# Rescheduling of the row-max path and of the attention LayerNorm across Pool, ScalarE, TensorE and the SP queue

A Trainium2 kernel in raw Bass, reviewed for correctness before it was run.

## The reference

~~~python
import numpy as np
import jax
import jax.numpy as jnp
def _softmax(x, axis=-1):
    return jax.nn.softmax(x, axis=axis)
def _gelu(x):
    return jax.nn.gelu(x, approximate=True)
def _silu(x):
    return jax.nn.silu(x)
def _sigmoid(x):
    return jax.nn.sigmoid(x)
def _layernorm(x, axis=-1, eps=1e-05):
    m = jnp.mean(x, axis=axis, keepdims=True)
    v = jnp.var(x, axis=axis, keepdims=True)
    return (x - m) / jnp.sqrt(v + eps)
def _scatter_add(tgt, idx, src, axis=0):
    return tgt.at[idx].add(src)
def _segment_sum(src, seg, n):
    return jax.ops.segment_sum(src, seg, n)
kernel_name = 'mk_macaron_d1_jaxref_r8_e16eb8'
def setup_inputs(seed: int=0):
    np.random.seed(seed)
    _w = jnp.asarray
    def _L0_attn_setup():
        import jax, jax.numpy as jnp
        import numpy as np
        B, S, E, H, G = (2, 256, 256, 16, 4)
        D = E // H
        key = jax.random.key(seed)
        ks = jax.random.split(key, 7)
        scale = 1.0 / np.sqrt(E)
        x = jax.random.normal(ks[0], (B, S, E), dtype=jnp.float32)
        Wq = jax.random.normal(ks[1], (H, E, D), dtype=jnp.float32) * scale
        bq = jax.random.normal(ks[2], (H, D), dtype=jnp.float32) * 0.02
        Wk = jax.random.normal(ks[3], (G, E, D), dtype=jnp.float32) * scale
        bk = jax.random.normal(ks[4], (G, D), dtype=jnp.float32) * 0.02
        Wv = jax.random.normal(ks[5], (G, E, D), dtype=jnp.float32) * scale
        bv = jax.random.normal(ks[6], (G, D), dtype=jnp.float32) * 0.02
        return {'x': x, 'Wq': Wq, 'bq': bq, 'Wk': Wk, 'bk': bk, 'Wv': Wv, 'bv': bv}
    _L0_attn_in = _L0_attn_setup()
    def _L0_ffn_setup():
        import jax, jax.numpy as jnp
        import numpy as np
        D_MODEL = 256
        D_EXPERT = 1024
        EPS = 1e-08
        def ternary_quant(w):
            scale = jnp.mean(jnp.abs(w)) + EPS
            q = jnp.clip(jnp.round(w / scale), -1.0, 1.0) * scale
            return w + jax.lax.stop_gradient(q - w)
        key = jax.random.key(seed)
        k_x, k_up, k_gate, k_down = jax.random.split(key, 4)
        std_in = 1.0 / np.sqrt(D_MODEL)
        std_exp = 1.0 / np.sqrt(D_EXPERT)
        return {'x': jax.random.normal(k_x, (4, 256, D_MODEL), dtype=jnp.float32), 'W_up': jax.random.normal(k_up, (D_EXPERT, D_MODEL), dtype=jnp.float32) * std_in, 'W_gate': jax.random.normal(k_gate, (D_EXPERT, D_MODEL), dtype=jnp.float32) * std_in, 'W_down': jax.random.normal(k_down, (D_MODEL, D_EXPERT), dtype=jnp.float32) * std_exp}
    _L0_ffn_in = _L0_ffn_setup()
    _d = {'L0_attn_x': _L0_attn_in['x'], 'L0_attn_Wq': _L0_attn_in['Wq'], 'L0_attn_bq': _L0_attn_in['bq'], 'L0_attn_Wk': _L0_attn_in['Wk'], 'L0_attn_bk': _L0_attn_in['bk'], 'L0_attn_Wv': _L0_attn_in['Wv'], 'L0_attn_bv': _L0_attn_in['bv'], 'L0_ffn_W_up': _L0_ffn_in['W_up'], 'L0_ffn_W_gate': _L0_ffn_in['W_gate'], 'L0_ffn_W_down': _L0_ffn_in['W_down']}
    _x0 = _d['L0_attn_x']
    _d['L0_attn_x'] = jax.random.normal(jax.random.fold_in(jax.random.key(seed), 1), (16, 256, 256), dtype=_x0.dtype)
    del _x0
    return _d
def reference(L0_attn_x, L0_attn_Wq, L0_attn_bq, L0_attn_Wk, L0_attn_bk, L0_attn_Wv, L0_attn_bv, L0_ffn_W_up, L0_ffn_W_gate, L0_ffn_W_down):
    def _L0_attn_ref(x, Wq, bq, Wk, bk, Wv, bv):
        import jax, jax.numpy as jnp
        import numpy as np
        B, S, E, H, G = (2, 256, 256, 16, 4)
        D = E // H
        h, e, d = Wq.shape
        g = Wk.shape[0]
        per = h // g
        s = x.shape[1]
        q = jnp.einsum('bse,hed->bhsd', x, Wq) + bq[None, :, None, :]
        kg = jnp.einsum('bse,ged->bgsd', x, Wk) + bk[None, :, None, :]
        vg = jnp.einsum('bse,ged->bgsd', x, Wv) + bv[None, :, None, :]
        k = jnp.repeat(kg, per, axis=1)
        v = jnp.repeat(vg, per, axis=1)
        scores = jnp.einsum('bhqd,bhkd->bhqk', q, k) * (1.0 / np.sqrt(d))
        causal = jnp.triu(jnp.ones((s, s), dtype=bool), k=1)
        scores = jnp.where(causal[None, None, :, :], -jnp.inf, scores)
        attn = jax.nn.softmax(scores, axis=-1)
        out = jnp.einsum('bhqk,bhkd->bhqd', attn, v)
        return out.transpose(0, 2, 1, 3).reshape(x.shape[0], s, h * d)
    def _L0_ffn_ref(x, W_up, W_gate, W_down):
        import jax, jax.numpy as jnp
        import numpy as np
        D_MODEL = 256
        D_EXPERT = 1024
        EPS = 1e-08
        def ternary_quant(w):
            scale = jnp.mean(jnp.abs(w)) + EPS
            q = jnp.clip(jnp.round(w / scale), -1.0, 1.0) * scale
            return w + jax.lax.stop_gradient(q - w)
        wu = ternary_quant(W_up)
        wg = ternary_quant(W_gate)
        wd = ternary_quant(W_down)
        up = jnp.einsum('bsd,ed->bse', x, wu)
        gate = jnp.einsum('bsd,ed->bse', x, wg)
        hidden = jax.nn.silu(up) * gate
        return jnp.einsum('bse,de->bsd', hidden, wd)
    x = L0_attn_x
    x = x + 0.5 * _L0_ffn_ref(_layernorm(x, axis=-1), L0_ffn_W_up, L0_ffn_W_gate, L0_ffn_W_down)
    x = x + _L0_attn_ref(_layernorm(x, axis=-1), L0_attn_Wq, L0_attn_bq, L0_attn_Wk, L0_attn_bk, L0_attn_Wv, L0_attn_bv)
    x = x + 0.5 * _L0_ffn_ref(_layernorm(x, axis=-1), L0_ffn_W_up, L0_ffn_W_gate, L0_ffn_W_down)
    return x
_drawn_inputs = setup_inputs
def setup_inputs(seed=0):
    import zlib
    import numpy as np
    out = dict(_drawn_inputs(seed))
    spreads = {}
    factors = {'L0_attn_bq': 8.0, 'L0_attn_bk': 8.0}
    for name, (base, spread) in spreads.items():
        noise = np.random.default_rng([zlib.crc32(name.encode()), seed]).standard_normal(out[name].shape)
        drawn = base * np.exp(spread * noise) if base else spread * noise
        out[name] = jnp.asarray(drawn.astype(out[name].dtype))
    for name, factor in factors.items():
        out[name] = (out[name] * factor).astype(out[name].dtype)
    return out
~~~

## The kernel before

This version passed the check below.

Parts that the change does not touch are left out, as marked.

~~~python
from contextlib import ExitStack
import concourse.bass as bass
from concourse import mybir
P = 128
ALU = mybir.AluOpType
ACT = mybir.ActivationFunctionType
AXX = mybir.AxisListType.X
F32 = mybir.dt.float32
F16 = mybir.dt.float16
U32 = mybir.dt.uint32
I32 = mybir.dt.int32
RMAX = bass.bass_isa.ReduceOp.max
LN_EPS = 1e-5
QUANT_EPS = 1e-8
MASKED = -1e30
QK_BOUND = 2048.0
MAX_UNIT = 4096.0
MAX_UNIT_TWICE = 0x6C006C00
EXPONENT_BITS = 0x7F800000
RSQRT_GUESS = 0x5F3759DF
RSTD_STEPS = 12
BATCHES = [[(0, 0), (0, 1)], [(0, 2)], [(0, 3), (0, 4)], [(0, 5), (0, 6)], [(1, 0), (1, 1)], [(0, 7), (1, 2)],
           [(1, 3), (1, 4)], [(1, 5), (1, 6)], [(1, 7), (2, 0)], [(2, 1), (2, 2)], [(2, 3), (2, 4)], [(2, 5), (2, 6)],
           [(2, 7)]]
def macaron_block(nc, heads, x_in, w_qkv, b_qkv, w_up_t, w_gate_t, w_down_t, out):
    NB, S, D = x_in.shape
    H, G, DH = heads
    HPG = H // G
    F = w_up_t.shape[1]
    ND = D // P
    NE = F // P
    TC = 512
    TT = TC // P
    NC = NB * S // TC
    BC = TC // S
    QT = S // P
    NT = NC * TT
    HH = H // 2
    VW = 32
# ... lines 40 to 42 left out
    q_scr = nc.dram_tensor("q_scratch", (2, 2, DH, H // 2, 2, TC), F16)
    k_scr = nc.dram_tensor("k_scratch", (2, 2, 2, DH, G, TC), F16)
    with ExitStack() as ctx:
        def sb(name, shape, dt=F32):
            return ctx.enter_context(nc.sbuf_tensor(name, shape, dt))
        def sem(name):
            return ctx.enter_context(nc.semaphore(name))
# ... lines 50 to 72 left out
        NB_LN = len(BATCHES)
# ... lines 74 to 102 left out
        bank = [ctx.enter_context(nc.psum_tensor(f"bank{i}", [P, 512], F32)) for i in range(8)]
        U, GT, ACC, TR = bank[0:2], bank[2:4], bank[4:6], bank[6:8]
        SM, ST, PV, MI = bank[0:3], bank[3:5], bank[5], bank[6:8]
        MT = PV[0:2 * QT * HH, S:S + P // 2].bitcast(F16)
        FIRST_MT = ST[0][0:2 * QT * HH, 0:P // 2].bitcast(F16)
        ld_w = [[sem(f"ld_w{m}{half}") for half in range(2)] for m in range(3)]
        ld_x0, ld_x1, ld_xr = sem("ld_x0"), sem("ld_x1"), sem("ld_xr")
        ld_attn = sem("ld_attn")
        const_ready = sem("const_ready")
        pool_self = sem("pool_self")
        abs_ready = sem("abs_ready")
        wsum_ready = sem("wsum_ready")
        dve_self = sem("dve_self")
        tern_ready = sem("tern_ready")
        thr_ready = sem("thr_ready")
        most_ready = sem("most_ready")
        bound_ready = sem("bound_ready")
        attn_w_ready = sem("attn_w_ready")
        ln_stats, ln_mv, ln_rstd = sem("ln_stats"), sem("ln_mv"), sem("ln_rstd")
        xn_ready = sem("xn_ready")
        shift_ready = sem("shift_ready")
        xn_centred = sem("xn_centred")
        tr_ready = sem("tr_ready")
        xnh_ready, xnl_ready = sem("xnh_ready"), sem("xnl_ready")
        xh_ready, xl_ready = sem("xh_ready"), sem("xl_ready")
        u_ready, g_ready = sem("u_ready"), sem("g_ready")
        silu_ready, hid_ready = sem("silu_ready"), sem("hid_ready")
        hh_ready, hl_ready = sem("hh_ready"), sem("hl_ready")
        acc_ready, res_done = sem("acc_ready"), sem("res_done")
        xT_ready = sem("xT_ready")
        qkv_ready = sem("qkv_ready")
        qkv_hi, qkv_lo = sem("qkv_hi"), sem("qkv_lo")
        vT_ready, vtr_ready, val_ready = sem("vT_ready"), sem("vtr_ready"), sem("val_ready")
        scr_written = sem("scr_written")
        st_loaded = [[sem(f"st_loaded{n}{seq}") for seq in range(2)] for n in range(2)]
        sm_ready, sm_done = sem("sm_ready"), sem("sm_done")
        mxhi_ready, mxlo_ready = sem("mxhi_ready"), sem("mxlo_ready")
# ... lines 140 to 148 left out
        N_SCR, N_ST = 4, 4
        def batch_of(q):
            place = (q // NC, q % NC)
            n = [place in batch for batch in BATCHES].index(True)
            return n, TT * BATCHES[n].index(place)
        NG = NB * G
# ... lines 155 to 158 left out
        def _(sp):
            def load_weights(m, w):
                for half in range(2):
                    sp.dma_start(w_raw[:, m, half * F:(half + 1) * F].rearrange("p (t n) -> p t n", n=w.shape[1]),
                                 w.rearrange("(a t p) n -> a p t n", a=2, p=P)[half]).then_inc(ld_w[m][half], 16)
            sp.dma_start(x[:, 0:TT, :], x_dram[:, 0:TT, :]).then_inc(ld_x0, 16)
            sp.dma_start(x[:, TT:2 * TT, :], x_dram[:, TT:2 * TT, :]).then_inc(ld_x1, 16)
            load_weights(0, w_up_t)
            load_weights(1, w_gate_t)
            load_weights(2, w_down_t)
            sp.dma_start(wqkv[:, :, :], w_qkv.rearrange("(t p) n -> p t n", p=P)).then_inc(ld_attn, 16)
            sp.dma_start(b_col[:, :], b_qkv).then_inc(ld_attn, 16)
            sp.dma_start(x[:, 2 * TT:NT, :], x_dram[:, 2 * TT:NT, :]).then_inc(ld_xr, 16)
            def x_parts(n, par):
                if not isinstance(n, int) or n > 1:
                    sp.wait_ge(g_ready, NE * (n - 1))
                    sp.sem_inc(sp_passed)
                for part, source, ready, done in ((xh, xnh, xnh_ready, xh_ready), (xl, xnl, xnl_ready, xl_ready)):
                    sp.wait_ge(ready, n)
                    sp.sem_inc(sp_passed)
                    sp.dma_start_transpose(part[:, par, :, :, :].rearrange("p t d q -> p (t d) q"),
                                           source[:, :, :].rearrange("p t d -> p (t d)")).then_inc(done, 16)
            def write_keys(c, par):
                sp.wait_ge(qkv_lo, 3 * c + 1)
                for twice in range(2):
                    sp.dma_start(k_scr[par, :, twice].rearrange("a d g t -> (d g) a t"),
                                 k_hl[G * DH:P, :, :]).then_inc(scr_written, 16)
            def write_queries(c, par, m):
                sp.wait_ge(qkv_lo, 3 * c + m + 2)
                sp.dma_start(q_scr[par, :, :, :, m].rearrange("a d h t -> (d h) a t"),
                             q_hl[:, :, m, :]).then_inc(scr_written, 16)
            def read_scratch(c, par, seq):
                sp.wait_ge(scr_written, 16 * N_SCR * (c + 1))
                cols, loaded = slice(seq * S, (seq + 1) * S), st_loaded[par][seq]
                for n in range(2):
                    sp.dma_start(q_st[2 * n * DH:(2 * n + 2) * DH, par, seq, :, :],
                                 q_scr[par].rearrange("a d h m t -> (a d) (h m) t")[:, :, cols]).then_inc(loaded, 16)
                sp.dma_start(k_st[0:4 * DH, par, :, cols],
                             k_scr[par].rearrange("a w d g t -> (a w d) g t")[:, :, cols]).then_inc(loaded, 16)
                sp.dma_start(q_st[64:66, par, seq, :, :], q_st[66:68, par, seq, :, :]).then_inc(loaded, 16)
            def load_max(b, k, half):
                par, seq = k // 2 % 2, k % 2
                sp.wait_ge(mx_ready, 2 * b + half + 1)
                for part in range(2):
                    sp.dma_start(q_st[64 + part:65 + part, par, seq, half * HH:(half + 1) * HH, :].rearrange("o h (t q) -> o (h t) q", t=QT),
                                 mx_hl[part * QT * HH:(part + 1) * QT * HH, half, :]).then_inc(mx_loaded[half], 16)
            def attention_pair(pair, last):
                c0 = 2 * pair
                for k in range(4):
                    b, odd = 2 * c0 + k, k % 2
                    c, par = c0 + k // 2, k // 2
                    for g in range(G):
                        if g in (0, 2) and not (last and k == 3):
                            load_max(b + 1, k + 1, g // 2)
                        if not odd and g == 3 and not last:
                            write_keys(c + 2, par)
                        if odd and g == 0 and not last:
                            write_queries(c + 2, par, 0)
                        if odd and g == 1 and not last:
                            write_queries(c + 2, par, 1)
                        if odd and g == 2 and not last:
                            sp.wait_ge(st_ready, 3 * G * b)
                            read_scratch(c + 2, par, 0)
                            sp.wait_ge(st_ready, 3 * G * (b + 1))
                            read_scratch(c + 2, par, 1)
                        if last and k == 2 and g == 2:
                            x_parts(NC, 0)
            x_parts(1, 1)
            for i in range(1, NC // 2):
                x_parts(2 * i, 0)
                x_parts(2 * i + 1, 1)
            sp.wait_ge(const_ready, 3)
            write_keys(0, 0)
            write_queries(0, 0, 0)
# ... lines 233 to 245 left out
            x_parts(NC + 1, 1)
            def store(t0, n):
                sp.wait_ge(res_done, 2 + NT + t0 + n)
                sp.dma_start(out_dram[:, bass.ds(t0, n), :], x[:, bass.ds(t0, n), :]).then_inc(out_done, 16)
            for i in range(NC // 2 - 1):
                for par in range(2):
# ... lines 252 to 254 left out
            for t in range(TT):
                store(TT * (NC - 1) + t, 1)
            sp.wait_ge(out_done, 16 * (NC - 1 + TT))
        @block.gpsimd
        def _(pool):
# ... lines 260 to 273 left out
            step(pool.affine_select(out=mask[:, P:S], in_=mask[:, P:S], compare_op=ALU.is_ge, fill=MASKED,
                                    base=0, pattern=[[-1, P]], channel_multiplier=1))
            def causal(n, par):
                pool.wait_ge(exp_done, 3 * n + 3)
                pool.sem_inc(pool_passed)
# ... lines 279 to 284 left out
            def max_parts(b, half):
                pool.wait_ge(sm_done, 3 * (G * b + 2 * half + 2))
                if b:
                    pool.wait_ge(mxT_ready, 2 * b + half - 1)
                heads = rowmax[:, b % 2, :, half * HH:(half + 1) * HH].rearrange("p t h -> p h t")
                pool.tensor_copy(mx_q[:, half, 0, :, :], heads).then_inc(mxhi_ready, 1)
                pool.wait_ge(mxhi_ready, 2 * b + half + 1)
                pool.tensor_tensor(mx_q[:, half, 1, :, :], heads, mx_q[:, half, 0, :, :],
                                   ALU.subtract).then_inc(mxlo_ready, 1)
            def attention_pair(pair, last):
                c0 = 2 * pair
                for k in range(4):
                    b, odd = 2 * c0 + k, k % 2
                    c = c0 + k // 2
                    for g in range(G):
                        end = last and k == 3
                        if odd and g in (2, 3):
                            add_output(b - 1, g - 2, 3 - g)
                        if g in (0, 2) and not end:
                            max_parts(b + 1, g // 2)
                        if not (end and g == 3):
                            causal(4 * b + g + 1, (g + 1) % 2)
                    if last and k == 3:
                        normed_parts(NC + 1, 2 * NC + 1, TT, xnl_ready, NC)
                    if odd:
                        add_output(b, 0, 0)
                        add_output(b, 1, 1)
            def add_output(b, n, qt):
                pool.wait_ge(onorm_ready, 2 * b + n + 3)
                tile = x[:, 2 * b + qt, :]
                pool.tensor_tensor(tile, tile, o_norm[:, qt, :], ALU.add).then_inc(xadd_done, 1)
            centred = [0]
            def centre_chunk(q, t0, last_read, count):
                n, at = batch_of(q)
                pool.wait_ge(ln_rstd, RSTD_STEPS * (n + 1))
                pool.wait_ge(last_read, count)
                pool.tensor_tensor(xn[:, :, :], x[:, t0:t0 + TT, :], mv[:, n, at:at + TT, 0:1].to_broadcast([P, TT, D]),
                                   ALU.subtract).then_inc(xn_centred, 1)
                centred[0] += 1
            def scale_chunk(q):
                n, at = batch_of(q)
                pool.wait_ge(xn_centred, centred[0])
                pool.tensor_tensor(xn[:, :, :], xn[:, :, :], rstd[:, n, at:at + TT].unsqueeze(2).to_broadcast([P, TT, D]),
                                   ALU.mult).then_inc(xn_ready, 1)
            def normed_chunk(q, t0, last_read, count):
                centre_chunk(q, t0, last_read, count)
                scale_chunk(q)
            def low_part(n, q):
                pool.wait_ge(xnh_ready, n)
                pool.wait_ge(xn_ready, q + 1)
                pool.wait_ge(xl_ready, 16 * n)
                pool.tensor_tensor(xnl[:, :, :], xn[:, :, :], xnh[:, :, :], ALU.subtract).then_inc(xnl_ready, 1)
            def normed_parts(n, q, t0, last_read, count):
                centre_chunk(q, t0, last_read, count)
                k, at = batch_of(q)
                pool.wait_ge(xn_centred, centred[0])
                pool.wait_ge(xh_ready, 16 * n)
                pool.tensor_tensor(xnh[:, :, :], xn[:, :, :], rstd[:, k, at:at + TT].unsqueeze(2).to_broadcast([P, TT, D]),
                                   ALU.mult).then_inc(xnh_ready, 1)
                pool.wait_ge(xnh_ready, n)
                scale_chunk(q)
                low_part(n, q)
            low_part(1, 1)
            step(pool.memset(val[:, :, :, :, :], 0.0))
            pool.memset(val[:, :, :, :, DH:DH + 1], 1.0).then_inc(const_ready, 1)
            pool.wait_ge(const_ready, 2)
            pool.memset(o_norm[:, :, :], 0.0).then_inc(xadd_done, 2)
            pool.wait_ge(xadd_done, 2)
            low_part(2, 2)
            pool.wait_ge(xnl_ready, 2)
            pool.memset(q_st[64:P, :, :, :, :].bitcast(U32), 0).then_inc(const_ready, 1)
            pool.wait_ge(const_ready, 3)
            for c in range(3, NC - 1):
                low_part(c, c)
            pool.wait_ge(most_ready, 1)
            pool.partition_all_reduce(qk_bound[:, :], qk_most[:, :], P, RMAX).then_inc(bound_ready, 1)
            low_part(NC - 1, NC - 1)
            normed_chunk(NC, 0, xnl_ready, NC - 1)
            normed_chunk(NC + 1, TT, tr_ready, 4)
            centre_chunk(NC + 2, 2 * TT, tr_ready, 6)
            max_parts(0, 0)
            scale_chunk(NC + 2)
            max_parts(0, 1)
            causal(0, 0)
            for i in range(NC // 2 - 1):
                attention_pair(i, False)
            attention_pair(NC // 2 - 1, True)
            for c in range(2, NC):
                low_part(NC + c, 2 * NC + c)
        @block.scalar
        def _(act):
            def abs_sum(m, half):
                act.wait_ge(ld_w[m][half], 16)
                if m or half:
                    act.wait_ge(abs_ready, 2 * m + half)
                act.activation(w_abs[:, 0:F], w_raw[:, m, half * F:(half + 1) * F], ACT.Abs,
                               accum_out=w_sum[:, m, half:half + 1]).then_inc(abs_ready, 1)
            def first_x_high(d):
                act.wait_ge(tr_ready, d + 1)
                act.activation(xh[:, 0, :, d, :], TR[d][:, :].rearrange("p (t q) -> p t q", t=TT),
                               ACT.Copy).then_inc(xh_ready, 16 // ND)
            def feed_forward(ph):
# ... lines 387 to 400 left out
                def first_chunk(e):
                    if e < 2:
                        abs_sum(2, e)
                    if e in (2, 3):
# ... lines 405 to 408 left out
                        if e == 3:
                            ins.then_inc(xn_ready, 1)
                def next_normed(c, begin):
                    n, (k, at) = NC * ph + c, batch_of(2 * NC * ph + c)
                    def part(e):
                        if e == begin:
                            act.wait_ge(shift_ready, k + 1)
                            act.wait_ge(xh_ready, 16 * n)
                            for t in range(TT):
                                ins = act.activation(xnh[:, t, :], x[:, TT * c + t, :], ACT.Identity,
                                                     scale=rstd[:, k, at + t:at + t + 1], bias=shift[:, k, at + t:at + t + 1])
                            ins.then_inc(xnh_ready, 1)
                        if e == begin + 1:
                            if n > 1:
                                act.wait_ge(xnl_ready, n - 1)
                            for t in range(TT):
                                ins = act.activation(xn[:, t, :], x[:, TT * c + t, :], ACT.Identity,
                                                     scale=rstd[:, k, at + t:at + t + 1], bias=shift[:, k, at + t:at + t + 1])
                            ins.then_inc(xn_ready, 1)
                    return part
                def hidden_high(s, par, e):
# ... lines 430 to 447 left out
            def xT_copy(c, tiles=range(ND)):
                for d in tiles:
                    act.wait_ge(tr_ready, 2 * (c + 1) + d + 1)
                    act.activation(xT[:, d, :], MI[d][:, :], ACT.Copy).then_inc(xT_ready, 1)
            def key_high(c):
# ... lines 453 to 466 left out
            def val_copy(c, par):
                act.wait_ge(vtr_ready, c + 1)
                act.activation(val[:, par, :, :, 0:DH],
                               MI[1][:, 0:TT * G * DH].rearrange("p (t g d) -> p t g d", t=TT, g=G),
                               ACT.Copy).then_inc(val_ready, 1)
            def max_copy(b, half):
                act.wait_ge(mxT_ready, 2 * b + half + 1)
                if not (isinstance(b, int) and b == 0):
# ... lines 475 to 482 left out
            def attention_pair(pair, last):
                c0 = 2 * pair
                for k in range(4):
                    b, odd = 2 * c0 + k, k % 2
                    c, par = c0 + k // 2, k // 2
                    for g in range(G):
                        n, end = 4 * b + g, last and k == 3
                        ahead = (n + 1, 4 * k + g + 1)
                        if not (end and g == 3):
                            exps(*ahead, range(0, 1))
                        if not last:
                            if not odd and g == 2:
                                key_high(c + 2)
                            if not odd and g == 3:
                                query_high(c + 2, 0)
                            if odd and g == 1:
                                query_high(c + 2, 1)
                        if not (end and g == 3):
                            exps(*ahead, range(1, 3))
                        if not odd and g == 0 and not last:
                            xT_copy(c + 2, range(0, 1))
                        if end and g == 3:
                            act.activation(silu[:, 1, 0:1], silu[:, 1, 0:1], ACT.Silu)
                        act.wait_ge(pv_ready, n + 1)
                        if g in (0, 2) and not end:
                            max_copy(b + 1, g // 2)
                        act.activation(oT[:, odd, g, :], PV[:, 0:S], ACT.Copy).then_inc(oT_ready, 1)
                        if odd and g == 3 and not last:
                            val_copy(c + 2, par)
                        if not odd and g == 0 and not last:
                            xT_copy(c + 2, range(1, 2))
                        if not odd and g == 2 and not last:
                            values(c + 2)
                        if not last and (odd, g) in NORM_PLACES:
                            normed_tile(NC + c + 3, 2 * c + 8, NORM_PLACES.index((odd, g)))
            NORM_PLACES = [(0, 3), (1, 0), (1, 2), (1, 3)]
            def normed_tile(q, count, t):
                k, at = batch_of(q)
                if t == 0:
                    act.wait_ge(shift_ready, k + 1)
                    act.wait_ge(tr_ready, count)
                ins = act.activation(xn[:, t, :], x[:, TT * (q % NC) + t, :], ACT.Identity,
                                     scale=rstd[:, k, at + t:at + t + 1], bias=shift[:, k, at + t:at + t + 1])
                if t == TT - 1:
                    ins.then_inc(xn_ready, 1)
            def attention():
                xT_copy(1)
                act.activation(silu[:, 0, 0:1], silu[:, 0, 0:1], ACT.Exp)
                key_high(1)
                values(1)
                query_high(1, 0)
                max_copy(0, 0)
                query_high(1, 1)
                max_copy(0, 1)
                val_copy(1, 1)
                act.sem_inc(oT_ready)
                exps(0, 0, range(3))
                for i in range(NC // 2 - 1):
                    attention_pair(i, False)
                attention_pair(NC // 2 - 1, True)
            act.wait_ge(const_ready, 1)
            act.activation(silu[:, 1, 0:1], ones[:, 0:1], ACT.Silu)
            for m in range(2):
                for half in range(2):
# ... lines 547 to 553 left out
        def _(dve):
# ... lines 555 to 566 left out
            def ternary(m, half):
# ... lines 568 to 570 left out
                dve.scalar_tensor_tensor(out=(wT_up, wT_gate)[m][:, :, cols], in0=raw, scalar=w_thr[:, m, 0:1],
                                         in1=neg, op0=ALU.is_gt, op1=ALU.subtract).then_inc(tern_ready, 1)
            def ternary_down(half):
                raw, neg = w_raw[:, 2, half * F:(half + 1) * F], w_neg[2 + half].rearrange("p e n -> p (e n)")
                dve.wait_ge(tern_ready, 4)
                step(dve.tensor_scalar(neg, raw, w_thr[:, 2, 1:2], None, ALU.is_lt))
                dve.scalar_tensor_tensor(out=wT_down[:, half * 4:half * 4 + 4, :].rearrange("p e n -> p (e n)"), in0=raw,
                                         scalar=w_thr[:, 2, 0:1], in1=neg, op0=ALU.is_gt,
                                         op1=ALU.subtract).then_inc(tern_ready, 1)
            counted = {"stats": 0, "moments": 0}
            def ln_stats_of(q, tiles):
# ... lines 582 to 620 left out
            def ln_shift(n):
                w = TT * len(BATCHES[n])
                dve.wait_ge(ln_rstd, RSTD_STEPS * (n + 1))
                dve.scalar_tensor_tensor(out=shift[:, n, 0:w], in0=mv[:, n, 0:w, 0], scalar=-1.0, in1=rstd[:, n, 0:w],
                                         op0=ALU.mult, op1=ALU.mult).then_inc(shift_ready, 1)
            def ln_first():
                dve.wait_ge(ld_x0, 16)
# ... lines 628 to 634 left out
                for t in range(TT):
                    ins = dve.tensor_scalar(xn[:, t, :], x[:, t, :], mv[:, 0, t, 0:1], rstd[:, 0, t:t + 1],
                                            ALU.subtract, ALU.mult)
                ins.then_inc(xn_ready, 1)
            def first_x_low(d):
                dve.wait_ge(xh_ready, 16 // ND * (d + 1))
                dve.tensor_tensor(xl[:, 0, :, d, :], TR[d][:, :].rearrange("p (t q) -> p t q", t=TT), xh[:, 0, :, d, :],
                                  ALU.subtract).then_inc(xl_ready, 16 // ND)
            def feed_forward(ph):
                def norm_beside(c, e):
# ... lines 645 to 682 left out
                def chunk(c, par, down, beside=None):
                    first = c == 0
                    for e in range(NE):
# ... lines 686 to 690 left out
                        dve.scalar_tensor_tensor(out=hid[:, e % 4, :], in0=silu[:, e % 2, :], scalar=h_unit[:, 0:1],
                                                 in1=GT[e % 2][:, :], op0=ALU.mult, op1=ALU.mult).then_inc(hid_ready, 1)
                        if e:
                            hidden_low(s - 1, par, e - 1)
# ... lines 695 to 701 left out
                def hidden_low(s, par, e):
                    dve.wait_ge(hh_ready, s + 1)
                    dve.tensor_tensor(hl[:, par, e, :], hid[:, e % 4, :], hh[:, par, e, :],
                                      ALU.subtract).then_inc(hl_ready, 1)
                def residual(c, t):
                    dve.wait_ge(acc_ready, NT * ph + TT * c + t + 1)
                    tile = x[:, TT * c + t, :]
                    dve.scalar_tensor_tensor(out=tile, in0=ACC[t % 2][:, 0:D], scalar=y_scale[:, 1:2], in1=tile,
                                             op0=ALU.mult, op1=ALU.add).then_inc(res_done, 1)
                def start(e):
                    if e == 0:
                        ternary(1, 1)
                    if e == 1:
                        for t in range(TT):
                            ins = dve.tensor_scalar(xnh[:, t, :], x[:, TT + t, :], mv[:, 0, TT + t, 0:1],
                                                    rstd[:, 0, TT + t:TT + t + 1], ALU.subtract, ALU.mult)
                        ins.then_inc(xnh_ready, 1)
                    if e == 3:
                        scale_of(2)
# ... lines 721 to 753 left out
            def projection_ends(e):
# ... lines 755 to 763 left out
                if e == 5:
                    dve.scalar_tensor_tensor(out=qk_most[:, :], in0=qk_ends[:, 1, :], scalar=-1.0, in1=qk_ends[:, 0, :],
                                             op0=ALU.mult, op1=ALU.max).then_inc(most_ready, 1)
            def projection_scales():
                dve.wait_ge(bound_ready, 1)
# ... lines 769 to 777 left out
                dve.tensor_scalar(qk_scale[:, 4:5], qk_scale[:, 6:7], float(DH) ** -0.5, None,
                                  ALU.mult).then_inc(attn_w_ready, 1)
            def scale_projections():
                dve.wait_ge(attn_w_ready, 1)
                dve.tensor_scalar(wqkv[:, :, P:3 * P], wqkv[:, :, P:3 * P], qk_scale[:, 2:3], None, ALU.mult)
                dve.tensor_scalar(wqkv[:, :, G * DH:P], wqkv[:, :, G * DH:P], qk_scale[:, 3:4], None,
                                  ALU.mult).then_inc(attn_w_ready, 1)
                dve.tensor_scalar(b_col[:, 1:3], b_col[:, 1:3], qk_scale[:, 2:3], None, ALU.mult)
                dve.tensor_scalar(b_col[G * DH:P, 0:1], b_col[G * DH:P, 0:1], qk_scale[G * DH:P, 3:4], None,
                                  ALU.mult).then_inc(attn_w_ready, 1)
            def key_low(c):
                dve.wait_ge(qkv_hi, 3 * c + 1)
                dve.scalar_tensor_tensor(out=k_hl[G * DH:P, 1, :], in0=MI[0][G * DH:P, :], scalar=b_col[G * DH:P, 0:1],
                                         in1=k_hl[G * DH:P, 0, :], op0=ALU.add, op1=ALU.subtract).then_inc(qkv_lo, 1)
            def query_low(c, m):
                dve.wait_ge(qkv_hi, 3 * c + m + 2)
                dve.scalar_tensor_tensor(out=q_hl[:, 1, m, :], in0=MI[1 - m][:, :], scalar=b_col[:, m + 1:m + 2],
                                         in1=q_hl[:, 0, m, :], op0=ALU.add, op1=ALU.subtract).then_inc(qkv_lo, 1)
            def row_max(n, seq_par, g, i, batch=0, steps=()):
                dve.wait_ge(sm_ready, 3 * n + i + 1)
# ... lines 798 to 819 left out
            def first_parts():
                dve.wait_ge(xn_ready, 2 * NC + 1)
                dve.wait_ge(xh_ready, 16 * NC)
                dve.tensor_copy(xnh[:, :, :], xn[:, :, :]).then_inc(xnh_ready, 1)
                dve.wait_ge(xl_ready, 16 * NC)
                dve.wait_ge(xnh_ready, NC)
                dve.tensor_tensor(xnl[:, :, :], xn[:, :, :], xnh[:, :, :], ALU.subtract).then_inc(xnl_ready, 1)
            def attention_pair(pair, last):
                c0 = 2 * pair
# ... lines 829 to 898 left out
        def _(pe):
# ... lines 900 to 907 left out
            def x_transposes(q, ready):
                pe.wait_ge(xn_ready, q + 1)
                for d in range(ND):
                    for ready_sem, count in ready[d]:
                        pe.wait_ge(ready_sem, count)
                    for t in range(TT):
                        ins = pe.transpose(TR[d][:, t * P:(t + 1) * P], xn[:, t, d * P:(d + 1) * P], ident32[:, :])
                    ins.then_inc(tr_ready, 1)
            def up_or_gate(s, e, par, gate):
                w, banks, done = (wT_gate, GT, g_ready) if gate else (wT_up, U, u_ready)
# ... lines 918 to 924 left out
            def feed_forward(ph):
# ... lines 926 to 984 left out
                for t in range(TT):
# ... lines 986 to 993 left out
                    if ph == 0:
# ... lines 995 to 997 left out
                        if t < 3:
                            project_all(1, t)
            def project(c, m, part):
                half, d = part // ND, part % ND
                cols = slice(half * S, (half + 1) * S)
                if m == 0 and part < ND:
                    if isinstance(c, int) and c == 0:
                        pe.wait_ge(attn_w_ready, 3)
                    pe.wait_ge(xT_ready, 2 * c + 1 + part)
                if m == 2 and part == 0:
                    pe.wait_ge(vT_ready, c + 1)
# ... lines 1009 to 1023 left out
            def max_scores(n, k, g, parts=range(3)):
                par, at = k // 2 % 2, k % 2 * S
                for i in parts:
# ... lines 1027 to 1035 left out
                    ins.then_inc(sm_ready, 1)
            def max_transposes(b, half):
                pe.wait_ge(mxlo_ready, 2 * b + half + 1)
                if b + half:
# ... lines 1040 to 1076 left out
            PLACES = [(1, 1), (1, 2), (1, 3), (2, 0), (2, 1), (2, 2), (3, 0), (3, 1), (3, 2), (4, 0), (4, 2), (5, 0)]
            def attention_pair(pair, last):
                c0 = 2 * pair
                for k in range(4):
                    b, odd = 2 * c0 + k, k % 2
                    c, par = c0 + k // 2, k // 2
                    for g in range(G):
                        n, end = 4 * b + g, last and k == 3
                        lead = (n + 6, k + (g + 6) // 4, (g + 2) % 4)
                        ahead = not (end or (last and k == 2 and g >= 2))
                        def projection(place):
                            if (4 * odd + g, place) in PLACES and not last:
                                at = PLACES.index((4 * odd + g, place))
                                project(c + 2, at // 4, at % 4)
                        following = (n + 1, b + (g + 1) // 4, k + (g + 1) // 4, (g + 1) % 4)
                        if ahead:
                            if g == 2:
                                pe.wait_ge(st_loaded[1 - par][odd], 16 * N_ST * (pair + par + 1))
                            if odd or g:
                                max_scores(*lead, range(0, 1))
                        projection(0)
                        if not (end and g == 3):
                            scores(*following, range(0, 1))
                        if ahead:
                            max_scores(*lead, range(1, 2))
                        projection(1)
                        if not (end and g == 3):
                            scores(*following, range(1, 2))
                        if ahead:
                            max_scores(*lead, range(2, 3))
                        projection(2)
                        if not odd and g == 0 and not last:
                            x_transposes(NC + c + 2, [[(onorm_ready, 2 * b + 1)], [(onorm_ready, 2 * b + 2)]])
                        if odd and g in (0, 2):
                            i = g // 2
                            output_transposes(b - 1, k - 1, 1 - i, (qkv_lo, 3 * (c + 2) + 2 + i) if not last else
                                              (onorm_ready, 2 * b - i))
                        if not (end and g == 3):
                            scores(*following, range(2, 3))
                        if end and g > 1:
                            if g == 2:
                                pe.wait_ge(xh_ready, 16 * (NC + 1))
                                pe.wait_ge(xl_ready, 16 * (NC + 1))
                            up_or_gate(64, 0, 0, g == 3)
                        if g == 0 and not odd:
                            pe.wait_ge(val_ready, c + 1)
                        pe.wait_ge(oT_ready, n + 1)
                        if g in (0, 2) and not end:
                            max_transposes(b + 1, g // 2)
                        outputs(n, k, g)
                        if odd and g == 3 and not last:
                            val_transposes(c + 2, (onorm_ready, 2 * b + 1))
                        projection(3)
                        if odd and g == 3:
                            if not end:
                                max_scores(n + 7, k + 2, 2, range(0, 1))
                            output_transposes(b, k, 0, (onorm_ready, 2 * b + 2))
                            output_transposes(b, k, 1, (onorm_ready, 2 * b + 1) if last else (val_ready, c + 3))
            def attention():
                pe.wait_ge(st_loaded[0][1], 16 * N_ST)
                max_scores(4, 1, 0)
                pe.wait_ge(res_done, NT + 2)
                max_transposes(0, 1)
                val_transposes(1, (qkv_lo, 5))
# ... lines 1141 to 1154 left out
def kernel(L0_attn_x, L0_attn_Wq, L0_attn_bq, L0_attn_Wk, L0_attn_bk, L0_attn_Wv, L0_attn_bv,
# ... lines 1156 to 1173 left out
    for name, a in laid.items():
        a = _np.ascontiguousarray(a)
        arrays[f"in_{name}_dram"] = a
        args.append(nc.dram_tensor(f"in_{name}_dram", a.shape, _mybir.dt.from_np(a.dtype), kind="ExternalInput").ap())
    out = nc.dram_tensor("out_0_dram", x.shape, _mybir.dt.from_np(x.dtype), kind="ExternalOutput").ap()
# ... lines 1179 to 1182 left out
~~~

## The change

The change rebalances the attention phase. Row-max transposes, copies and loads move from groups 0 and 2 to groups 1 and 3, and Pool runs the causal mask before it splits the maxima, so the max path no longer sits between the value matmuls and their evacuation. Pool's two-pass LayerNorm (centre, then scale) becomes one `tensor_scalar` per tile with two pointer scalars. Chunk `NC + 2` moves to ScalarE through `normed_tile`, and the remaining ScalarE norm tiles are spread evenly over the groups.

~~~diff
--- before.py
+++ after.py
@@ -120,9 +120,8 @@
         attn_w_ready = sem("attn_w_ready")
         ln_stats, ln_mv, ln_rstd = sem("ln_stats"), sem("ln_mv"), sem("ln_rstd")
         xn_ready = sem("xn_ready")
         shift_ready = sem("shift_ready")
-        xn_centred = sem("xn_centred")
         tr_ready = sem("tr_ready")
         xnh_ready, xnl_ready = sem("xnh_ready"), sem("xnl_ready")
         xh_ready, xl_ready = sem("xh_ready"), sem("xl_ready")
         u_ready, g_ready = sem("u_ready"), sem("g_ready")
@@ -198,18 +197,19 @@
                 sp.dma_start(q_st[64:66, par, seq, :, :], q_st[66:68, par, seq, :, :]).then_inc(loaded, 16)
             def load_max(b, k, half):
                 par, seq = k // 2 % 2, k % 2
                 sp.wait_ge(mx_ready, 2 * b + half + 1)
+                heads = slice(half * HH, (half + 1) * HH)
                 for part in range(2):
-                    sp.dma_start(q_st[64 + part:65 + part, par, seq, half * HH:(half + 1) * HH, :].rearrange("o h (t q) -> o (h t) q", t=QT),
+                    sp.dma_start(q_st[64 + part:65 + part, par, seq, heads, :].rearrange("o h (t q) -> o (h t) q", t=QT),
                                  mx_hl[part * QT * HH:(part + 1) * QT * HH, half, :]).then_inc(mx_loaded[half], 16)
             def attention_pair(pair, last):
                 c0 = 2 * pair
                 for k in range(4):
                     b, odd = 2 * c0 + k, k % 2
                     c, par = c0 + k // 2, k // 2
                     for g in range(G):
-                        if g in (0, 2) and not (last and k == 3):
+                        if g in (1, 3) and not (last and k == 3):
                             load_max(b + 1, k + 1, g // 2)
                         if not odd and g == 3 and not last:
                             write_keys(c + 2, par)
                         if odd and g == 0 and not last:
@@ -299,51 +299,39 @@
                     for g in range(G):
                         end = last and k == 3
                         if odd and g in (2, 3):
                             add_output(b - 1, g - 2, 3 - g)
+                        if not (end and g == 3):
+                            causal(4 * b + g + 1, (g + 1) % 2)
                         if g in (0, 2) and not end:
                             max_parts(b + 1, g // 2)
-                        if not (end and g == 3):
-                            causal(4 * b + g + 1, (g + 1) % 2)
                     if last and k == 3:
-                        normed_parts(NC + 1, 2 * NC + 1, TT, xnl_ready, NC)
+                        normed_parts(NC + 1, 2 * NC + 1, xnl_ready, NC)
                     if odd:
                         add_output(b, 0, 0)
                         add_output(b, 1, 1)
             def add_output(b, n, qt):
                 pool.wait_ge(onorm_ready, 2 * b + n + 3)
                 tile = x[:, 2 * b + qt, :]
                 pool.tensor_tensor(tile, tile, o_norm[:, qt, :], ALU.add).then_inc(xadd_done, 1)
-            centred = [0]
-            def centre_chunk(q, t0, last_read, count):
+            def normed_chunk(q, last_read, count):
                 n, at = batch_of(q)
                 pool.wait_ge(ln_rstd, RSTD_STEPS * (n + 1))
                 pool.wait_ge(last_read, count)
-                pool.tensor_tensor(xn[:, :, :], x[:, t0:t0 + TT, :], mv[:, n, at:at + TT, 0:1].to_broadcast([P, TT, D]),
-                                   ALU.subtract).then_inc(xn_centred, 1)
-                centred[0] += 1
-            def scale_chunk(q):
-                n, at = batch_of(q)
-                pool.wait_ge(xn_centred, centred[0])
-                pool.tensor_tensor(xn[:, :, :], xn[:, :, :], rstd[:, n, at:at + TT].unsqueeze(2).to_broadcast([P, TT, D]),
-                                   ALU.mult).then_inc(xn_ready, 1)
-            def normed_chunk(q, t0, last_read, count):
-                centre_chunk(q, t0, last_read, count)
-                scale_chunk(q)
+                for t in range(TT):
+                    ins = pool.tensor_scalar(xn[:, t, :], x[:, TT * (q % NC) + t, :], mv[:, n, at + t, 0:1],
+                                             rstd[:, n, at + t:at + t + 1], ALU.subtract, ALU.mult)
+                ins.then_inc(xn_ready, 1)
             def low_part(n, q):
                 pool.wait_ge(xnh_ready, n)
                 pool.wait_ge(xn_ready, q + 1)
                 pool.wait_ge(xl_ready, 16 * n)
                 pool.tensor_tensor(xnl[:, :, :], xn[:, :, :], xnh[:, :, :], ALU.subtract).then_inc(xnl_ready, 1)
-            def normed_parts(n, q, t0, last_read, count):
-                centre_chunk(q, t0, last_read, count)
-                k, at = batch_of(q)
-                pool.wait_ge(xn_centred, centred[0])
+            def normed_parts(n, q, last_read, count):
+                normed_chunk(q, last_read, count)
+                pool.wait_ge(xn_ready, q + 1)
                 pool.wait_ge(xh_ready, 16 * n)
-                pool.tensor_tensor(xnh[:, :, :], xn[:, :, :], rstd[:, k, at:at + TT].unsqueeze(2).to_broadcast([P, TT, D]),
-                                   ALU.mult).then_inc(xnh_ready, 1)
-                pool.wait_ge(xnh_ready, n)
-                scale_chunk(q)
+                pool.tensor_copy(xnh[:, :, :], xn[:, :, :]).then_inc(xnh_ready, 1)
                 low_part(n, q)
             low_part(1, 1)
             step(pool.memset(val[:, :, :, :, :], 0.0))
             pool.memset(val[:, :, :, :, DH:DH + 1], 1.0).then_inc(const_ready, 1)
@@ -358,13 +346,11 @@
                 low_part(c, c)
             pool.wait_ge(most_ready, 1)
             pool.partition_all_reduce(qk_bound[:, :], qk_most[:, :], P, RMAX).then_inc(bound_ready, 1)
             low_part(NC - 1, NC - 1)
-            normed_chunk(NC, 0, xnl_ready, NC - 1)
-            normed_chunk(NC + 1, TT, tr_ready, 4)
-            centre_chunk(NC + 2, 2 * TT, tr_ready, 6)
+            normed_chunk(NC, xnl_ready, NC - 1)
+            normed_chunk(NC + 1, tr_ready, 4)
             max_parts(0, 0)
-            scale_chunk(NC + 2)
             max_parts(0, 1)
             causal(0, 0)
             for i in range(NC // 2 - 1):
                 attention_pair(i, False)
@@ -502,11 +488,11 @@
                         if not odd and g == 0 and not last:
                             xT_copy(c + 2, range(0, 1))
                         if end and g == 3:
                             act.activation(silu[:, 1, 0:1], silu[:, 1, 0:1], ACT.Silu)
+                        if g in (1, 3) and not end:
+                            max_copy(b + 1, g // 2)
                         act.wait_ge(pv_ready, n + 1)
-                        if g in (0, 2) and not end:
-                            max_copy(b + 1, g // 2)
                         act.activation(oT[:, odd, g, :], PV[:, 0:S], ACT.Copy).then_inc(oT_ready, 1)
                         if odd and g == 3 and not last:
                             val_copy(c + 2, par)
                         if not odd and g == 0 and not last:
@@ -514,9 +500,9 @@
                         if not odd and g == 2 and not last:
                             values(c + 2)
                         if not last and (odd, g) in NORM_PLACES:
                             normed_tile(NC + c + 3, 2 * c + 8, NORM_PLACES.index((odd, g)))
-            NORM_PLACES = [(0, 3), (1, 0), (1, 2), (1, 3)]
+            NORM_PLACES = [(0, 1), (0, 3), (1, 1), (1, 3)]
             def normed_tile(q, count, t):
                 k, at = batch_of(q)
                 if t == 0:
                     act.wait_ge(shift_ready, k + 1)
@@ -527,8 +513,10 @@
                     ins.then_inc(xn_ready, 1)
             def attention():
                 xT_copy(1)
                 act.activation(silu[:, 0, 0:1], silu[:, 0, 0:1], ACT.Exp)
+                for t in range(TT):
+                    normed_tile(NC + 2, 6, t)
                 key_high(1)
                 values(1)
                 query_high(1, 0)
                 max_copy(0, 0)
@@ -1096,8 +1084,10 @@
                                 max_scores(*lead, range(0, 1))
                         projection(0)
                         if not (end and g == 3):
                             scores(*following, range(0, 1))
+                        if g in (1, 3) and not end:
+                            max_transposes(b + 1, g // 2)
                         if ahead:
                             max_scores(*lead, range(1, 2))
                         projection(1)
                         if not (end and g == 3):
@@ -1120,10 +1110,8 @@
                             up_or_gate(64, 0, 0, g == 3)
                         if g == 0 and not odd:
                             pe.wait_ge(val_ready, c + 1)
                         pe.wait_ge(oT_ready, n + 1)
-                        if g in (0, 2) and not end:
-                            max_transposes(b + 1, g // 2)
                         outputs(n, k, g)
                         if odd and g == 3 and not last:
                             val_transposes(c + 2, (onorm_ready, 2 * b + 1))
                         projection(3)
~~~

## The check

The check is the build for the chip, then a run in the instruction-level simulator with its race detector on. The run must end, and the outputs must be finite and agree with the reference within bounds. The ways it can end:

A. it passes
B. a data race: two accesses to the same memory (SBUF, PSUM or DRAM) that nothing orders, a PSUM bank conflict among them
C. a semaphore race: a wait that different increments can meet, or an increment or clear that is not ordered with a wait and can change what the wait sees
D. deadlock or hang: instructions wait on each other for ever, whether the build finds the cycle, the simulator stops, or the run times out
E. NaN or inf turns up in an output or on the way
F. wrong values: finite, but they differ from the reference by more than the check allows
G. a read of memory that was never written or still holds another tile's data, or an access out of bounds
H. the build refuses the kernel: no space, an operand or instruction that the hardware rules do not allow, or a check of the builder such as low-precision accumulation
I. the chip stops the program with an error

## The review, before the run

Sizes used: NC = 8, TT = 4, G = 4, HH = 8, S = 256, n = 4b + g.

**PV bank (least trusted).** `MT = PV[0:2 * QT * HH, S:S + P // 2]` occupies partitions 0-31 and columns 256-319 of the bank whose columns 0-255 take `outputs(n)` and are read by `act.activation(oT..., PV[:, 0:S])`. The bytes are disjoint, but the bank and quadrant 0 are the same. The Trainium skill's PSUM page says two engines on one bank and quadrant collide even at disjoint columns.

The old order was closed. PE ran `pe.wait_ge(oT_ready, n + 1)`, `max_transposes`, `outputs(n)`. ScalarE ran `act.wait_ge(pv_ready, n + 1)`, `max_copy`, the oT copy. The next `oT_ready` wait therefore covered both reads.

The new order opens two pairs:

1. `max_transposes(b + 1, g // 2)` now runs before `pe.wait_ge(oT_ready, n + 1)`, so ScalarE's oT copy of n-1 may still be reading PV.
   - The preceding `scores(n+1, 0)` uses one of two ST banks. By the three-units-per-group counts it needs the exp of unit 3n+1, which ScalarE issues before oT(n-1).
   - `mxlo_ready` comes from Pool after `causal(n)`, which waits for `exp_done` 3n+3. ScalarE issues those exps before oT(n-1) too.
   - Neither chain reaches the oT copy.

2. `max_copy(b + 1, g // 2)` now precedes `act.wait_ge(pv_ready, n + 1)`. PE's `outputs(n)` waits for `oT_ready` n+1, meaning oT(n-1), which lies before this `max_copy` on ScalarE.
   - `scores(n+1, 2)` only proves that exp(n+1, 0) finished, which is also before `max_copy`.
   - PE may write PV while ScalarE reads MT.

Both first arise at n = 1 with `max_transposes(1, 0)`. The hidden wait under `if b + half:` could help only the first pair. It precedes the transposes, so it cannot order `outputs(n)` after the later `max_copy`. `FIRST_MT` in another bank, and `pe.wait_ge(res_done, NT + 2)` before `max_transposes(0, 1)`, suggest bank-level ordering was needed before.

**MT bytes.** `max_transposes` at g = 3 follows PE's `oT_ready` wait of g = 2, which covers `max_copy` of g = 1. Safe.

**xn and xn_ready.** `normed_tile(NC + 2, 6, t)` waits for `tr_ready` 6, so PE has finished reading chunk NC+1 and the count is already NC+2. ScalarE raises it to NC+3, which `x_transposes(NC + 2)` expects. Safe.

**Shift data.** (1, 2) is the second half of batch 5. `ln_shift` writes all 8 columns, and (0, 7) of the same batch already used `shift_ready` 6. Safe.

**Pool LayerNorm.** `TT * (q % NC)` gives the old tile offsets 0, 4 and 4. The last tile carries the increment. `normed_parts` waits for `xn_ready` q+1 before its copy, and xnh keeps its `xh_ready` wait. The same `tensor_scalar` form is already used on VectorE. Values agree to rounding.

**mx_q and rowmax.** `max_parts(b+1, half)` still waits for the transposes of (b, half) through `mxT_ready`. Putting `causal` first adds only a wait for exps that PE and ScalarE reach without it.

**Max loads.** Half 0, copied at g = 1, is needed by PE at g = 3. Half 1, copied at g = 3, is needed at g = 1 of the next sequence. There is no cycle in the steady state.

**Possible hang.** In the last pair at k = 2, `x_parts(NC, 0)` at g = 2 now precedes `load_max(..., 1)` at g = 3. If VectorE runs `first_parts` only after work that PE issues at k = 3, g = 1 or later, SP would block. The call site is hidden, but SP's own placement suggests it comes early enough.

**NORM_PLACES.** The first tile moves from (0, 3) to (0, 1). Its `tr_ready` 2c+8 was already awaited by `xT_copy` at g = 0. `shift_ready` must arrive two groups earlier, which is probably met.

**Chances.** A 0.23, B 0.62, C 0.02, D 0.08, E 0.01, F 0.01, G 0.01, H 0.01, I 0.01.

Forecast: B

## The result

The version failed with a data race.

~~~text
PsumBankConflict: PSUM bank conflict (core 0): PE WRITE(bank5) and the earlier Activation READ(bank5) both use PSUM bank 5, partitions 0-31, and nothing orders them: the earlier instruction is Activation instruction #218 and engine PE is only synchronized with Activation instructions through #216. Two engines may not access one 2048-byte PSUM bank within the same 32-partition quadrant at the same time, reads included and whether or not their bytes overlap (here partitions 0-127 on Activation and 0-31 on PE): the bank is one single-ported RAM per partition and the hardware does not arbitrate. On trn2 the NEFF runs to completion and NRT reports TRAINIUM_NC_ERROR_TYPE_PSUM_COLLISION (NRT_EXEC_COMPLETED_WITH_ERR, code 1004), a colliding read can return corrupted data and a colliding Activation or DVE write is mostly dropped; measured for every pairing of a PE write, an Activation read or write and a DVE read or write in one block, clean across quadrants and across banks. Order the two with a semaphore wait, or put them on different banks. (neuron-cc's scheduler fences such pairs, in a pass concourse does not run; Tile serializes the accesses to each PSUM bank.)
Prior Instruction I-1509 : ACT Activation wait:S[pv_ready]>=1 out=[dt.float32@shared_set+3072:[[6144, 128], [1, 256]]] in=[dt.float32@bank5_set:[[512, 128], [1, 256]], 0, 1, 0] func=ActivationFunctionType.Copy  update:S[oT_ready]++1
Current Instruction I-6584 :  PE Matmult wait:S[mx_ready]>=2 out=[dt.float16@bank5_set+512:[[1024, 32], [1, 128]]] in=[dt.float16@ident16_set:[[128, 128], [1, 128]], dt.float16@mx_q_set:[[64, 128], [1, 32]]] start_tensor_calc=True stop_tensor_calc=True is_transpose=True tile_size=(128, 32) tile_position=(0, 0)  update:S[mxT_ready]++1
~~~

## The repair

A later version passed the same check. Against the failing version:

~~~diff
--- before.py
+++ after.py
@@ -483,21 +483,21 @@
                                 query_high(c + 2, 0)
                             if odd and g == 1:
                                 query_high(c + 2, 1)
                         if not (end and g == 3):
                             exps(*ahead, range(1, 3))
                         if not odd and g == 0 and not last:
                             xT_copy(c + 2, range(0, 1))
                         if end and g == 3:
                             act.activation(silu[:, 1, 0:1], silu[:, 1, 0:1], ACT.Silu)
+                        act.wait_ge(pv_ready, n + 1)
                         if g in (1, 3) and not end:
                             max_copy(b + 1, g // 2)
-                        act.wait_ge(pv_ready, n + 1)
                         act.activation(oT[:, odd, g, :], PV[:, 0:S], ACT.Copy).then_inc(oT_ready, 1)
                         if odd and g == 3 and not last:
                             val_copy(c + 2, par)
                         if not odd and g == 0 and not last:
                             xT_copy(c + 2, range(1, 2))
                         if not odd and g == 2 and not last:
                             values(c + 2)
                         if not last and (odd, g) in NORM_PLACES:
                             normed_tile(NC + c + 3, 2 * c + 8, NORM_PLACES.index((odd, g)))
@@ -1079,20 +1079,18 @@
                         following = (n + 1, b + (g + 1) // 4, k + (g + 1) // 4, (g + 1) % 4)
                         if ahead:
                             if g == 2:
                                 pe.wait_ge(st_loaded[1 - par][odd], 16 * N_ST * (pair + par + 1))
                             if odd or g:
                                 max_scores(*lead, range(0, 1))
                         projection(0)
                         if not (end and g == 3):
                             scores(*following, range(0, 1))
-                        if g in (1, 3) and not end:
-                            max_transposes(b + 1, g // 2)
                         if ahead:
                             max_scores(*lead, range(1, 2))
                         projection(1)
                         if not (end and g == 3):
                             scores(*following, range(1, 2))
                         if ahead:
                             max_scores(*lead, range(2, 3))
                         projection(2)
                         if not odd and g == 0 and not last:
@@ -1105,18 +1103,20 @@
                             scores(*following, range(2, 3))
                         if end and g > 1:
                             if g == 2:
                                 pe.wait_ge(xh_ready, 16 * (NC + 1))
                                 pe.wait_ge(xl_ready, 16 * (NC + 1))
                             up_or_gate(64, 0, 0, g == 3)
                         if g == 0 and not odd:
                             pe.wait_ge(val_ready, c + 1)
                         pe.wait_ge(oT_ready, n + 1)
+                        if g in (1, 3) and not end:
+                            max_transposes(b + 1, g // 2)
                         outputs(n, k, g)
                         if odd and g == 3 and not last:
                             val_transposes(c + 2, (onorm_ready, 2 * b + 1))
                         projection(3)
                         if odd and g == 3:
                             if not end:
                                 max_scores(n + 7, k + 2, 2, range(0, 1))
                             output_transposes(b, k, 0, (onorm_ready, 2 * b + 2))
                             output_transposes(b, k, 1, (onorm_ready, 2 * b + 1) if last else (val_ready, c + 3))
~~~

## Which parts matter

Each of these was run through the same check:

- only the part of the repair at lines 492 to 494 (from `if g in (1, 3) and not end:`) of the failing version: failed with a data race, as before
- only the part of the repair at lines 1088 to 1089 (from `if g in (1, 3) and not end:`) of the failing version: deadlocked ("DeadlockException: Deadlock detected! / simulate(): machine quiescent with 10 timeline(s) still parked — deadlock: /   core 0 I-1519: parked on SemWait { wait: SyncWait { sync_type: semaphore, id: 154, ant_name: Some("mxT_ready"), wait_mode: sem_ge_imm, wait_value: Some(3), wait_reg: None }, receive_overhead_ns: 4 }")
- only the part of the repair at lines 1114 to 1114 (from `outputs(n, k, g)`) of the failing version: failed with a data race, as before
- the repair without its part at lines 492 to 494 (from `if g in (1, 3) and not end:`) of the failing version: failed with a data race ("PsumBankConflict: PSUM bank conflict (core 0): Activation READ(bank5) and the earlier PE WRITE(bank5) both use PSUM bank 5, partitions 0-31, and nothing orders them: the earlier instruction is PE instruction #1185 and engine Activation is only synchronized with PE instructions through #1180. Two engines may not access one 2048-byte PSUM bank within the same 32-partition quadrant at the same time, reads included and whether or not their bytes overlap (here partitions 0-31 on PE and 0-31 on Activation): the bank is one single-ported RAM per partition and t")
- the repair without its part at lines 1088 to 1089 (from `if g in (1, 3) and not end:`) of the failing version: failed with a data race, as before
- the repair without its part at lines 1114 to 1114 (from `outputs(n, k, g)`) of the failing version: deadlocked ("DeadlockException: Deadlock detected! / simulate(): machine quiescent with 10 timeline(s) still parked — deadlock: /   core 0 I-1520: parked on SemWait { wait: SyncWait { sync_type: semaphore, id: 154, ant_name: Some("mxT_ready"), wait_mode: sem_ge_imm, wait_value: Some(3), wait_reg: None }, receive_overhead_ns: 4 }")

## Why

**The fault.** `MT = PV[0:2 * QT * HH, S:S + P // 2]` lies in the same PSUM bank, bank 5, as the value outputs that ScalarE reads with `PV[:, 0:S]`. The columns are disjoint, but partitions 0-31 are common. The changed code breaks the ordering between PE and ScalarE on that bank in two places.

**Pair 1, the printed message.** PE now runs `max_transposes(b + 1, g // 2)` before `pe.wait_ge(oT_ready, n + 1)`.

- The prior instruction waits for `pv_ready>=1`, so it is the oT copy of n = 0.
- The current one waits for `mx_ready>=2` and raises `mxT_ready`. It fits `max_transposes(1, 0)`, which PE issues in trip b = 0, g = 1, so n = 1.
- Its operand comes through Pool. At k = 0, g = 0 Pool runs `causal(1, 1)`, which waits for `exp_done` 3·1 + 3 = 6, and then `max_parts(1, 0)`.
- In its trip n = 0 ScalarE issues the last exps of group 1, then `xT_copy(c + 2, range(0, 1))`, then the oT copy.

If each exp unit is one instruction (the body of `exps` is left out), the last exp, the xT copy and the oT copy are #216, #217 and #218. That matches "only synchronized with Activation instructions through #216". PE may therefore write bank 5 while the oT copy still reads it. `oT_ready` starts at 1 through `act.sem_inc(oT_ready)`, so waiting for n + 1 = 2 would have covered that copy, but PE waits for it too late.

**Pair 2, behind the first.** ScalarE now runs `max_copy` before `act.wait_ge(pv_ready, n + 1)`. The copy's wait on `mxT_ready` covers the transposes but not `outputs(n)`, which follows them on PE. The run without lines 492 to 494 shows this: an Activation read of partitions 0-31 against an earlier PE write to bank 5. By the visible lines that write is a matmul of `outputs`, since the transposes are ordered by `mxT_ready`. The body of `outputs` is left out, and the message names no trip.

**The repair.** Three parts are needed, and the runs decide this.

- Removing the early `max_transposes` (1088 to 1089) takes away pair 1. Without this part the first race stays.
- Adding it again after the `oT_ready` wait (1114) keeps the transposes in the program. Without it the run deadlocks. ScalarE's `max_copy` for b = 1, half 0 waits for `mxT_ready` 2·1 + 0 + 1 = 3. The third raise, from `max_transposes(1, 0)`, is nowhere in PE's stream, so no engine holds back that raise. It does not exist.
- Moving `max_copy` below the `pv_ready` wait (492 to 494) takes away pair 2. Alone it leaves the first race.

Line 1114 alone also leaves the first race, because the early call is still there.

This is a cure, not a way of silencing the check. PE again runs wait `oT_ready` n + 1, transposes, `outputs(n)`. ScalarE again runs wait `pv_ready` n + 1, `max_copy`, oT copy. PE's next write to the bank waits for an oT copy that ScalarE issues after `max_copy`. This is the order of the passing version before, now in groups 1 and 3.

**Not involved.** The move to groups 1 and 3, `causal` before `max_parts`, the later `load_max`, Pool's `tensor_scalar` LayerNorm, `normed_tile(NC + 2, 6, t)` and the new `NORM_PLACES` are unchanged in the version that passed.

**Not settled.** The runs do not show in how many trips the pairs were unordered. Keeping the early transposes but placing `MT` in another bank is not run.

## On a chip

It would be a real hazard: the Trainium skill's PSUM page measured a TensorE write against a ScalarE read on one bank and quadrant as raising `PSUM_COLLISION` (status 1004) even at disjoint columns, with colliding reads mostly returning wrong data. Here that could corrupt the value outputs in pair 1 or the row maxima in pair 2 whenever the accesses overlap in time. This rests on that page and the tool message; neither version was run on a chip.

## The review in hindsight

The forecast was right, and so was the cause. The deciding step was to treat the bank and quadrant, not the bytes, as the shared thing, then follow each semaphore chain from PE back to ScalarE and find "Neither chain reaches the oT copy." The trip it named, n = 1 with `max_transposes(1, 0)`, fits the waits in the message, `pv_ready>=1` and `mx_ready>=2`. Its second pair appeared in the run without lines 492 to 494.

One gap is real. It listed the `scores` and `mxlo_ready` chains but not the projections, whose `xT_ready` waits also tie PE to ScalarE. `xT_copy(c + 2, range(1, 2))` comes after the oT copy of n = 0, so a wait for it would have ordered pair 1. `PLACES` closes this: its first entry is `(1, 1)`, so `projection(1)` is the first to project, after the moved `max_transposes`.

The possible hang it raised did not occur: the version that passed keeps the same `load_max` and `x_parts` order.

## What to carry to other kernels

When an instruction that touches PSUM is moved across a semaphore wait, ask again what orders it against every other user of that bank and 32-partition quadrant, disjoint columns included. Check both directions, the earlier reader against the moved write and the later write against the moved read, because fixing one here uncovered the other. A wait that proves an operand is ready, such as `mxT_ready` or `mxlo_ready` here, does not prove that the bank is free unless its semaphore chain reaches the earlier accesses to that bank.
